# A change to a kernel

A Trainium2 kernel in raw Bass. Each change is traced through the code before it is run; then its result is given, and at the end why.

## The inputs

From the reference program:

~~~python
kernel_name = 'mk_gnn_preln_d2_gnn_r64_6399ad'
_drawn_inputs = setup_inputs
def setup_inputs(seed: int=0):
    np.random.seed(seed)
    _w = jnp.asarray
    def _rec_inputs():
        import jax
        import jax.numpy as jnp
        _gk = jax.random.key(seed)
        x = -0.0008691 + 1 * jax.random.normal(jax.random.fold_in(_gk, 1), (100000, 128), jnp.float32)
        _s = jax.random.randint(jax.random.fold_in(_gk, 2), (12500,), 0, 100000, jnp.int32)
        _d = jax.random.randint(jax.random.fold_in(_gk, 3), (12500,), 0, 100000, jnp.int32)
        _loop = jnp.arange(100000, dtype=jnp.int32)
        src = jnp.concatenate([_s, _d, _loop])
        dst = jnp.concatenate([_d, _s, _loop])
        _o = jnp.argsort(dst, stable=True)
        src = src[_o]
        dst = dst[_o]
        return (x, src, dst)
    x, src, dst = _rec_inputs()
    def _L0_gnn_setup():
        import jax, jax.numpy as jnp
        import numpy as np
        N = 10000
        E = 10000
        D_IN = 128
        D_OUT = 128
        key = jax.random.key(seed)
        k1, k2, k3, k4, k5, k6 = jax.random.split(key, 6)
        x = jax.random.normal(k1, (N, D_IN), dtype=jnp.float32)
        edge_index = jax.random.randint(k2, (2, E), 0, N, dtype=jnp.int64)
        s = 1.0 / np.sqrt(D_IN)
        W_self = jax.random.uniform(k3, (D_OUT, D_IN), jnp.float32, -s, s)
        b_self = jax.random.uniform(k4, (D_OUT,), jnp.float32, -s, s)
        W_neigh = jax.random.uniform(k5, (D_OUT, D_IN), jnp.float32, -s, s)
        b_neigh = jax.random.uniform(k6, (D_OUT,), jnp.float32, -s, s)
        return {'x': x, 'edge_index': edge_index, 'W_self': W_self, 'b_self': b_self, 'W_neigh': W_neigh, 'b_neigh': b_neigh}
    _L0_gnn_all = _L0_gnn_setup()
    _L0_gnn_in = {k: v for k, v in _L0_gnn_all.items() if k in ('W_self', 'b_self', 'W_neigh', 'b_neigh')}
    del _L0_gnn_all
    def _L1_gnn_setup():
        import jax, jax.numpy as jnp
        import numpy as np
        N_NODES = 100000
        N_EDGES = 9375
        D_FEAT = 128
        key = jax.random.key(seed)
        k1, k2 = jax.random.split(key)
        x = jax.random.normal(k1, (N_NODES, D_FEAT), dtype=jnp.float32)
        edge_index = jax.random.randint(k2, (2, N_EDGES), 0, N_NODES, dtype=jnp.int64)
        return {'x': x, 'edge_index': edge_index}
    _L1_gnn_all = _L1_gnn_setup()
    _L1_gnn_in = {k: v for k, v in _L1_gnn_all.items() if k in ()}
    del _L1_gnn_all
    return {'x': x, 'src': src, 'dst': dst, 'L0_gnn_W_self': _L0_gnn_in['W_self'], 'L0_gnn_b_self': _L0_gnn_in['b_self'], 'L0_gnn_W_neigh': _L0_gnn_in['W_neigh'], 'L0_gnn_b_neigh': _L0_gnn_in['b_neigh']}
def setup_inputs(seed=0):
    import zlib
    import numpy as np
    out = dict(_drawn_inputs(seed))
    spreads = {}
    factors = {}
    for name, (base, spread) in spreads.items():
        noise = np.random.default_rng([zlib.crc32(name.encode()), seed]).standard_normal(out[name].shape)
        drawn = base * np.exp(spread * noise) if base else spread * noise
        out[name] = jnp.asarray(drawn.astype(out[name].dtype))
    for name, factor in factors.items():
        out[name] = (out[name] * factor).astype(out[name].dtype)
    return out
~~~

## The kernel

This version passes the check below. Parts that the changes do not touch are left out, as marked.

~~~python
from contextlib import ExitStack
import concourse.bass as bass
from concourse import mybir
f32 = mybir.dt.float32
bf16 = mybir.dt.bfloat16
i32 = mybir.dt.int32
ALU = mybir.AluOpType
ACT = mybir.ActivationFunctionType
AX = mybir.AxisListType
P = 128
D = 128
BT = 8
GT = 4
PAIRS = BT // 2
ROWS = BT + PAIRS
DRAWS = 3
ROWS1 = BT + DRAWS
HALF = 32
XW = 132
SLOTS = 64
RING = (10, 8)
EARLY = 6
HR = (2, 4)
HT = 5
BANKS = 5
LOT = (5, 4)
LAG = (3, 2)
# ... lines 28 to 33 stand in the diff
SHIFT_AHEAD = 2
START_AHEAD = (1, 1, 1, 1, 2, 2, 2, 3, 3, 3)
EPS = 1e-5
SHIFT = 17
SAMPLE = 8
WIN = 208
LOOKED = 200
def padded_sizes(n, e):
    nodes = -(-n // (BT * P)) * (BT * P)
    edges = -(-e // P) * P
    assert edges - e <= nodes - n
    return nodes, edges, edges - e
def window_sizes(edges):
    per = -(-edges // (SAMPLE * P))
    return per, -(-(SAMPLE * P * per + WIN) // WIN) * WIN
def gnn(nc, x, src, dst, w_self, b_self, w_neigh, b_neigh, samples, pairs, out, loops):
    N, E = x.shape[0], src.shape[0]
    assert N < 1 << SHIFT and N % (BT * P) == 0 and dst.shape[0] == E + 1
    NB = N // (BT * P)
    NT = NB * BT
    ITERS = [(NB - GATHER_AHEAD - 1) // r for r in RING]
    ER = P
    EC = E // ER
    assert ER * EC == E
    TP = 112
    TB = NT // TP
    assert TP * TB == NT
    PER, REACH = window_sizes(E)
    LAST_SAMPLE = float(P * PER - 1)
    GROUP_BLOCKS = TP // BT
    COLS = GROUP_BLOCKS * PAIRS
    CHECKS = 8
    CUTS = (0, 6, 12)
    PRODUCTS = ((0, 1), (1, 2), (0, 2), (1, 0), (2, 1), (2, 0))
    LOOKUPS = (range(0, 2), range(2, TB))
    BEGIN = {2: 3, 3: 17, 4: 31, 5: 45, 6: 59}
    assert all(BEGIN[g] + 13 <= (GROUP_BLOCKS * g // LOT[0] - 1) * LOT[0] + LOT[0] - 1 - GATHER_AHEAD for g in BEGIN)
    RUNS_AT = 74
    MASK_AT, MOVE_AT, JOIN_AT = 73, 76, 84
    COUNT_AT, SUM_AT = 87, 90
    NO_LINK = float(1 << 26)
    TOP = float(P << SHIFT)
    NG = N // P
    def first(i, n):
        return isinstance(i, int) and i < n
    def place(l, turn, off):
        return turn * RING[l] + off, off % RING[l], turn + off // RING[l] + 1
    def landed(l, s, turn, off):
        before = 16 * PAIRS * len(range(s, NB, RING[0])) if l else 0
        return before + 16 * (PAIRS, DRAWS)[l] * place(l, turn, off)[2]
    def there(l, turn, off):
        return not isinstance(turn, int) or 0 <= turn * RING[l] + off < NB
    def due(k, ahead):
        return [i for i in range(NB) if i - min(ahead, (START_AHEAD + (ahead,) * NB)[i]) == k]
    def together(turn, off):
        if not there(1, turn, off):
            return 0
# ... lines 91 to 98 stand in the diff
        if l == 0:
            for off in range(-GATHER_AHEAD, NB + LAG[0]):
                step(0, off)
            return
        for off in range(-GATHER_AHEAD, RING[l]):
            step(0, off)
        with eng.Fori(1, ITERS[l]) as turn:
            for off in range(RING[l]):
                step(turn, off)
        for off in range(ITERS[l] * RING[l], NB + LAG[0]):
            step(0, off)
    def stores_before(l, turn, off):
        return turn * (RING[l] // HR[l]) + off // HR[l]
    def group_of(i):
        return min(i, NB - 1) // GROUP_BLOCKS
    def joins_at(k):
        return 1 if k == 2 else next((g for g in BEGIN if BEGIN[g] + 11 == k), None)
    def table_parts(table, banks):
        for k, (n0, n1) in enumerate(((0, 4 * GROUP_BLOCKS), (4 * GROUP_BLOCKS, NB))):
            for a in range(2):
                q = slice(SLOTS * a, SLOTS * a + SLOTS)
                yield (table[q, :, n0:n1].rearrange("p j n -> p n j"),
                       banks[k][q, 0:BT * (n1 - n0)].rearrange("p (n a j) -> p n a j", a=2, j=PAIRS)[:, :, a, :])
    def either(eng, fast, general):
        eng.wait_ge(s_flag, 1)
        with eng.If(eng.value_load(flag[0:1, 0:1], min_val=0, max_val=1)):
            fast()
        with eng.Else():
            general()
    x1_table = nc.dram_tensor("x1_table", (N, XW), f32, kind="Internal").ap()
    sum_out = nc.dram_tensor("sum_out", (N, XW), f32, kind="Internal").ap()
    sum_in = nc.dram_tensor("sum_in", (N, XW), f32, kind="Internal").ap()
    ctx = ExitStack()
    with ctx:
        def sb(name, shape, dt=f32):
            return ctx.enter_context(nc.sbuf_tensor(name, shape, dt))
        def ps(name, shape):
            return ctx.enter_context(nc.psum_tensor(name, shape, f32))
        def sem(name):
            return ctx.enter_context(nc.semaphore(name))
        ident = sb("ident", [P, P])
        ones = sb("ones", [P, P])
        halves = sb("halves", [P, 2], bf16)
        iota_n = sb("iota_n", [P, P])
        eps = sb("eps", [P, 1])
        wraw = sb("wraw", [P, 2, D])
        wsT = sb("wsT", [P, D])
        wnT = sb("wnT", [P, D])
        brow = sb("brow", [1, 2, D])
        bsum = sb("bsum", [1, 2, D])
        bpart = sb("bpart", [1, 3, GT, D], bf16)
        bias3 = sb("bias3", [P, GT * D], bf16)
        ones3 = sb("ones3", [P, P], bf16)
        parts1 = sb("parts1", [P, BT], bf16)
        es = sb("es", [ER, EC], i32)
        ed = sb("ed", [ER, EC], i32)
        S8 = sb("S8", [P, PER + 1], i32)
        S8f = sb("S8f", [P, PER + 1])
        next8 = sb("next8", [P, 1])
        start = sb("start", [TP, TB])
        end = sb("end", [TP, TB])
        cnt_in = sb("cnt_in", [TP, TB])
        seen = sb("seen", [TP, PER])
        ptr_f = sb("ptr_f", [TP, TB])
        ptr_i = sb("ptr_i", [TP, TB], i32)
        win = sb("win", [TP, TB, 2 * WIN], i32)
        mark = sb("mark", [TP, 3, LOOKED])
        wd = sb("wd", [TP, LOOKED])
        codes = sb("codes", [TP, TB, SLOTS])
        codes2 = sb("codes2", [TP, 2, SLOTS])
        codeT = sb("codeT", [P, PAIRS, GROUP_BLOCKS], i32)
        decoded = sb("decoded", [P, 4, PAIRS, GROUP_BLOCKS], i32)
        picked = sb("picked", [P, 3, PAIRS, GROUP_BLOCKS])
        fillrow = sb("fillrow", [P, PAIRS, NB])
        iota_2 = sb("iota_2", [P, PAIRS, P])
        dli = sb("dli", [TP, TB, SLOTS], i32)
        upto = sb("upto", [TP, TB, SLOTS])
# ... lines 176 to 180 left out
        SRC = sb("SRC", [P, PAIRS, NB + max(LOT)], i32)
        DL = sb("DL", [P, PAIRS, NB])
        DISL = sb("DISL", [P, PAIRS, NB])
        held = sb("held", [P, 3, PAIRS, NB])
        moved = sb("moved", [P, 3, PAIRS, NB])
        joint = sb("joint", [P, 2, NB])
        DL1 = sb("DL1", [P, PAIRS, NB])
        SRC1 = sb("SRC1", [P, DRAWS, NB + max(LOT)], i32)
        SLOT = ROWS * XW
        X = sb("X", [P, max(RING), SLOT])
        late = X[:, EARLY:max(RING), :].rearrange("p s c -> p (s c)")
        assert 3 * EC + 3 * NT <= (max(RING) - EARLY) * SLOT
# ... lines 193 to 195 left out
        IDX = sb("IDX", [P, max(RING), PAIRS], i32)
        ST = sb("ST", [P, max(RING), ROWS, 3])
        sd = sb("sd", [P, max(RING), ROWS])
        rstd = sb("rstd", [P, max(RING), ROWS])
        scale = sb("scale", [P, max(RING), ROWS])
        factor = sb("factor", [P, max(RING), ROWS])
        shift = sb("shift", [P, max(RING), ROWS])
        KEPT = (ROWS, DRAWS)
# ... lines 204 to 230 left out
        def got(s):
            return X[:, s, BT * XW:ROWS * XW].rearrange("p (k d) -> p k d", k=PAIRS)
# ... lines 233 to 273 left out
        s_part = sem("digit_cut")
# ... lines 275 to 278 left out
        s_found = sem("sample_rows_found")
# ... lines 280 to 283 left out
        s_facts = sem("edge_facts_ready")
        s_digits = sem("digits_ready")
# ... lines 286 to 303 left out
        x_loaded = [sem(f"x_loaded{s}") for s in range(max(RING))]
        gathered = [sem(f"gathered{s}") for s in range(max(RING))]
        stored = [[sem(f"stored{l}_{s}") for s in range(HR[l])] for l in range(2)]
        idx_staged = [sem(f"idx_staged{l}") for l in range(2)]
        idx_seen = [sem(f"idx_seen{l}") for l in range(2)]
# ... lines 309 to 314 left out
        row_scaled = sem("last_row_scaled")
        row_ready = sem("last_row_ready")
# ... lines 317 to 344 left out
        def _(sp):
# ... lines 346 to 364 left out
            def step(l, turn, off):
                old = off - LAG[l]
                if not there(l, turn, old):
# ... lines 368 to 373 left out
                if there(l, turn, old + RING[l]):
                    load(l, turn, old + RING[l])
                store(l, turn, old)
            for s in range(EARLY):
# ... lines 378 to 383 left out
            sp.wait_ge(s_found, 2)
            sp.wait_ge(s_facts, 2)
            sp.wait_ge(s_digits, 2 * len(CUTS))
            for s in range(EARLY, RING[0]):
# ... lines 388 to 399 left out
            for s in range(HR[0]):
                sp.wait_ge(stored[0][s], 16 * len(range(s, NB, HR[0])))
            def fast():
                for s in range(RING[1]):
                    load(1, 0, s)
                schedule(1, sp, lambda turn, off: step(1, turn, off))
                for s in range(HR[1]):
                    sp.wait_ge(stored[1][s], 16 * len(range(s, NB, HR[1])))
            def general():
                sp.wait_ge(g_clean, 1)
                for k, table in enumerate((sum_out, sum_in)):
                    with sp.Fori(0, NB) as i:
                        sp.dma_start(table[bass.ds(i * (BT * P), BT * P), :].rearrange("(p j) d -> p (j d)", p=P),
                                     g_zero).then_inc(g_zeroed, 16)
                    sp.wait_ge(g_zeroed, 16 * NB * (k + 1))
                for r, source, sums, target, w in ((2, x, sum_out, x1_table, XW), (4, x1_table, sum_in, out, D)):
                    sp.wait_ge(gs["put"][r - 1], 16 * EC)
                    def tile(n, r0):
                        v = D if r == 2 else XW
                        if not first(n, 1):
                            sp.wait_ge(gs["put"][r], 16 * n)
                        sp.dma_start(g_rows[:, 0:v], source[bass.ds(r0, P), 0:v]).then_inc(gs["got"][r], 16)
                        sp.dma_start(g_own, sums[bass.ds(r0, P), :]).then_inc(gs["got"][r], 16)
                        sp.dma_start(g_in, sum_in[bass.ds(r0, P), :]).then_inc(gs["got"][r], 16)
                        sp.wait_ge(gs["new"][r], n + 1)
                        sp.dma_start(target[bass.ds(r0, P), :], g_y[:, 0:w]).then_inc(gs["put"][r], 16)
                    tile(0, 0)
                    with sp.Fori(1, NG) as n:
                        tile(n, n * P)
                    sp.wait_ge(gs["put"][r], 16 * NG)
            either(sp, fast, general)
        @block.gpsimd
        def _(pool):
            nc.gpsimd.iota(starts, pattern=[[P, NT]], base=0, channel_multiplier=0,
                           allow_small_or_imprecise_dtypes=True).then_inc(s_const, 1)
            nc.gpsimd.iota(start[:, :], pattern=[[P * TP, TB]], base=0, channel_multiplier=P,
                           allow_small_or_imprecise_dtypes=True).then_inc(s_const, 1)
            nc.gpsimd.iota(S8f[:, PER:PER + 1], pattern=[[0, 1]], base=0, channel_multiplier=PER,
                           allow_small_or_imprecise_dtypes=True).then_inc(s_const, 1)
            nc.gpsimd.memset(ident[:, :], 0.0).then_inc(s_const, 1)
            pool.wait_ge(s_const, 4)
            nc.gpsimd.affine_select(out=ident[:, :], in_=ident[:, :], compare_op=ALU.not_equal, fill=1.0,
                                    base=0, pattern=[[-1, P]], channel_multiplier=1).then_inc(s_const, 1)
            nc.gpsimd.iota(iota_n[:, :], pattern=[[1, P]], base=0, channel_multiplier=0,
                           allow_small_or_imprecise_dtypes=True).then_inc(s_const, 1)
            nc.gpsimd.iota(fillrow[:, :, :], pattern=[[2, PAIRS], [BT * P, NB]], base=0, channel_multiplier=BT,
                           allow_small_or_imprecise_dtypes=True).then_inc(s_const, 1)
            def window(b):
                nc.gpsimd.indirect_dma_start(
                    win[:, b, :], None, pairs.rearrange("(r c) -> r c", c=2 * WIN),
                    bass.IndirectOffsetOnAxis(ap=ptr_i[:, b:b + 1], axis=1)).then_inc(s_win[b], 16)
            pool.wait_ge(s_ptr, 1)
            for b in LOOKUPS[0]:
                window(b)
            pool.wait_ge(s_ptr, len(LOOKUPS))
            for b in range(len(LOOKUPS[0]), TB):
                window(b)
            nc.gpsimd.iota(iota_2[:, 0:DRAWS, :], pattern=[[0, DRAWS], [1, P]], base=0, channel_multiplier=0,
                           allow_small_or_imprecise_dtypes=True).then_inc(s_const, 1)
            nc.gpsimd.iota(iota_2[:, DRAWS:PAIRS, :], pattern=[[0, 1], [1, P]], base=P, channel_multiplier=0,
                           allow_small_or_imprecise_dtypes=True).then_inc(s_const, 1)
            pool.wait_ge(s_pad, 1)
            def stage(l, turn, off):
                i, s, _ = place(l, turn, off)
                n = min(LOT[l], NB - i) if isinstance(i, int) else LOT[l]
                if not first(i, RING[l]):
                    pool.wait_ge(st_ready[l], i - RING[l] + LOT[l])
                    pool.sem_inc(idx_seen[l], 1)
                if l == 0:
                    pool.wait_ge(s_tab, group_of(i + n - 1) + 1)
                    pool.sem_inc(idx_seen[l], 1)
                nc.gpsimd.tensor_copy(IDX[:, s:s + n, 0:(PAIRS, DRAWS)[l]],
                                      (SRC, SRC1)[l][:, :, bass.ds(i, n)].rearrange("p k b -> p b k")
                                      ).then_inc(idx_staged[l], 1)
            def may_gather(l, turn, off):
                i, s, _ = place(l, turn, off)
                if not first(i, RING[l]):
                    pool.wait_ge(h_ready[l], 2 * (i - RING[l]) + 2)
                    pool.sem_inc(idx_seen[l], 1)
# ... lines 479 to 486 stand in the diff
            def last_row1(turn, off):
                i, s, _ = place(1, turn, off)
                r = ROWS1 - 1
                pool.wait_ge(norm_ready[1], lots(turn, off))
                pool.sem_inc(idx_seen[1], 1)
                if not first(i, HR[1]):
                    pool.wait_ge(agg_ready, i - HR[1] + 1)
                    pool.sem_inc(idx_seen[1], 1)
                h = H[1][:, off % HR[1], DRAWS - 1, :]
                nc.gpsimd.tensor_scalar(h, row(1, s, r), scale[:, s, r:r + 1], shift[:, s, r:r + 1],
                                        ALU.mult, ALU.add).then_inc(row_scaled, 1)
                pool.wait_ge(row_scaled, pool_rows(turn, off))
                pool.sem_inc(idx_seen[1], 1)
                nc.gpsimd.tensor_scalar(h, h, 0.0, None, ALU.max).then_inc(row_ready, 1)
            def last_row(turn, off):
                i, s, _ = place(0, turn, off)
                r = ROWS - 1
                pool.wait_ge(norm_ready[0], i + 1)
                pool.sem_inc(idx_seen[0], 1)
                if not first(i, HR[0]):
                    pool.wait_ge(aT_ps, i - HR[0] + 1)
                    pool.sem_inc(idx_seen[0], 1)
# ... lines 509 to 515 stand in the diff
                i, s, _ = place(1, turn, off)
                for k in range(n):
                    _, q, uses = place(1, turn, off + k)
                    pool.wait_ge(x_loaded[q], (uses + len(range(q, NB, RING[0]))) * 16)
                    pool.sem_inc(idx_seen[1], 1)
                    pool.wait_ge(gathered[q], landed(1, q, turn, off + k))
                    pool.sem_inc(idx_seen[1], 1)
                if not first(i, RING[1]):
                    pool.wait_ge(scale_made, lots(turn, off) - RING[1] // 2)
                    pool.sem_inc(idx_seen[1], 1)
                of_own = X[:, s:s + n, 0:BT * XW].rearrange("p n (j d) -> p n j d", j=BT)[:, :, :, D]
                of_got = X[:, s:s + n, BT * XW:ROWS * XW].rearrange("p n (k d) -> p n k d", k=PAIRS)[:, :, 0:DRAWS, D]
                nc.gpsimd.tensor_tensor(factor[:, s:s + n, 0:BT], of_own, of_own, ALU.mult)
                nc.gpsimd.tensor_tensor(factor[:, s:s + n, BT:ROWS1], of_got,
# ... lines 530 to 536 stand in the diff
                        pool.wait_ge(s_tab1, 2)
                        pool.sem_inc(idx_seen[1], 1)
                    factors(turn, off + 2, together(turn, off + 2))
                if l == 1 and there(l, turn, off + 1) and by_pool(off + 1):
                    last_row1(turn, off + 1)
                gathers(l, turn, off + GATHER_AHEAD)
            def gathers(l, turn, off):
                i, s, _ = place(l, turn, off)
                if there(l, turn, off + 1) and (off + 1) % LOT[l] == 0 and not (first(turn, 1) and off < 0):
                    stage(l, turn, off + 1)
                if not there(l, turn, off):
                    return
                may_gather(l, turn, off)
                table, w = ((x, D), (x1_table, XW))[l]
                for k in range((PAIRS, DRAWS)[l]):
                    nc.gpsimd.indirect_dma_start(
                        got(s)[:, k, 0:w], None, table,
                        bass.IndirectOffsetOnAxis(ap=IDX[:, s, k:k + 1], axis=0)).then_inc(gathered[s], 16)
            stage(0, 0, 0)
            schedule(0, pool, lambda turn, off: step(0, turn, off))
            def fast():
                for s in range(HR[0]):
                    pool.wait_ge(stored[0][s], 16 * len(range(s, NB, HR[0])))
                pool.wait_ge(s_tab1, 1)
                stage(1, 0, 0)
                schedule(1, pool, lambda turn, off: step(1, turn, off))
            def general():
                pool.wait_ge(g_zeroed, 16 * 2 * NB)
                for r, table, sums in ((0, x, sum_out), (1, None, sum_in), (3, x1_table, sum_in)):
                    if r == 3:
                        pool.wait_ge(gs["put"][2], 16 * NG)
                    def lot(c):
                        pool.wait_ge(gs["idx"][r], c + 1)
                        pool.sem_inc(idx_seen[0], 1)
                        if table is not None:
                            w = D if r == 0 else XW
                            nc.gpsimd.indirect_dma_start(
                                g_rows[0:ER, 0:w], None, table,
                                bass.IndirectOffsetOnAxis(ap=g_idx[0:ER, 1:2], axis=0)).then_inc(gs["got"][r], 16)
                        if not first(c, 1):
                            pool.wait_ge(gs["put"][r], 16 * c)
                            pool.sem_inc(idx_seen[0], 1)
                        nc.gpsimd.indirect_dma_start(
                            g_acc[0:ER, :], None, sums,
                            bass.IndirectOffsetOnAxis(ap=g_idx[0:ER, 0:1], axis=0)).then_inc(gs["old"][r], 16)
                        pool.wait_ge(gs["new"][r], c + 1)
                        pool.sem_inc(idx_seen[0], 1)
                        nc.gpsimd.indirect_dma_start(
                            sums, bass.IndirectOffsetOnAxis(ap=g_idx[0:ER, 0:1], axis=0),
                            g_new[0:ER, :], None).then_inc(gs["put"][r], 16)
                    lot(0)
                    with pool.Fori(1, EC) as c:
                        lot(c)
                    pool.wait_ge(gs["put"][r], 16 * EC)
            either(pool, fast, general)
        @block.scalar
        def _(act):
            def digit(n):
                act.wait_ge(s_part, n + 1)
                nc.scalar.activation(digits[:, n // 3, n % 3, 0:EC], part[:, n % 2, :], ACT.Copy, bias=1.0
                                     ).then_inc(s_digits, 1)
            def take_codes(g):
                act.wait_ge(s_codeT, g + 1)
                if g > 0:
                    act.wait_ge(s_tab, g)
                for a in range(2):
                    q = slice(SLOTS * a, SLOTS * a + SLOTS)
                    last = nc.scalar.activation(codeT[q, :, :].rearrange("p j n -> p n j"),
                                                turned(g)[q, :].rearrange("p (n a j) -> p n a j", a=2, j=PAIRS)[:, :, a, :],
                                                ACT.Copy, bias=TOP, scale=-1.0)
                last.then_inc(s_coded, 1)
            act.wait_ge(s_wT, 2)
            nc.scalar.copy(wsT[:, :], p_O[2][:, 0:D])
            nc.scalar.copy(wnT[:, :], p_O[2][:, D:2 * D]).then_inc(s_wcopied, 1)
            digit(0)
            digit(1)
            take_codes(0)
            for n in range(2, 2 * len(CUTS)):
                digit(n)
            def root0(turn, off):
                i, s, _ = place(0, turn, off)
                act.wait_ge(st_ready[0], i + 1)
                nc.scalar.activation(sd[:, s, :], ST[:, s, :, 2], ACT.Sqrt, bias=eps[:, 0:1], scale=1.0 / D
                                     ).then_inc(sd_ready[0], 1)
            def roots1(turn, off, n):
                i, s, _ = place(1, turn, off)
                act.wait_ge(st_ready[1], i + n)
                nc.scalar.activation(sd[:, s:s + n, 0:ROWS1], ST[:, s:s + n, 0:ROWS1, 2], ACT.Sqrt, bias=eps[:, 0:1],
                                     scale=1.0 / D).then_inc(sd_ready[1], 1)
            def normalise(l, turn, off, rows):
                i, s, _ = place(l, turn, off)
                y = off % HR[l]
                if rows[0] == 0:
                    act.wait_ge(norm_ready[l], lots(turn, off) if l else i + 1)
                    if not first(i, HR[l]):
                        act.wait_ge((aT_ps, agg_ready)[l], i - HR[l] + 1)
                        if l == 1:
                            act.wait_ge(y_ready, i - HR[1] + 1)
                if l == 1 and first(i, HR[1]) and i == HR[1] - 1:
                    act.wait_ge(s_disT, 2)
                for r in rows:
                    if l == 0:
                        o = H[0][:, y, r, :]
                    elif r >= BT:
                        o = H[1][:, y, r - BT, :]
                    else:
                        o = outs1[y][r % 2][:, P * (r // 2):P * (r // 2) + P]
                    last = nc.scalar.activation(o, row(l, s, r), ACT.Relu,
                                                bias=shift[:, s, r:r + 1], scale=scale[:, s, r:r + 1])
                    if r == BT - 1 or r == rows[-1] and r > BT:
                        last.then_inc(h_ready[l], 1)
            def spill_h(turn, off, g):
                i, _, _ = place(0, turn, off)
                act.wait_ge(hT_ps, 2 * i + g + 1)
                if not first(i, HT):
                    act.wait_ge(prod_ready[g], i - HT + 1)
                nc.scalar.copy(hT[:, off % HT, g, :], p_T[g][:, :]).then_inc(hT_sb, 1)
            def spill_a(turn, off, g):
                i, _, _ = place(0, turn, off)
                act.wait_ge(aT_ps, i + 1)
                nc.scalar.copy(aT[:, off % 2, g, :], p_T[g][:, :]).then_inc(aT_sb, 1)
            def dis(turn, off):
                i, _, _ = place(0, turn, off)
                act.wait_ge(counts_read, i + 1)
                if not first(i, HR[0]):
                    act.wait_ge(stored[0][off % HR[0]], stores_before(0, turn, off) * 16)
                nc.scalar.activation(made(0, off % HR[0])[:, :, D].rearrange("p (g j) -> p g j", g=2),
                                     rc[:, off % HT, :].rearrange("p (j g) -> p g j", g=2), ACT.Sqrt
                                     ).then_inc(dis_ready, 1)
            def step0(turn, off):
                starting = off < len(START_AHEAD)
                if not starting:
                    for i in due(off, ROOT_AHEAD):
                        root0(turn, i)
                if there(0, turn, off):
                    spill_h(turn, off, 0)
                    spill_h(turn, off, 1)
                if there(0, turn, off - 3):
                    dis(turn, off - 3)
                if starting:
                    for i in due(off, ROOT_AHEAD):
                        root0(turn, i)
                if there(0, turn, off + 1):
                    normalise(0, turn, off + 1, range(0, MID if joins_at(off) is None else CODES_AFTER))
                if joins_at(off) is not None:
                    take_codes(joins_at(off))
                    normalise(0, turn, off + 1, range(CODES_AFTER, MID))
                if off == RUNS_AT + 4:
                    act.wait_ge(s_runs, 1)
                    nc.scalar.activation(roots[:, :, :], upto[:, :, :], ACT.Sqrt, bias=ones[0:TP, 0:1]).then_inc(s_roots, 1)
                if there(0, turn, off):
# ... lines 688 to 694 stand in the diff
                if together(turn, off + 2):
                    roots1(turn, off + 2, together(turn, off + 2))
                if there(1, turn, off + 1):
                    normalise(1, turn, off + 1, range(MID1, ROWS1 - by_pool(off + 1)))
            schedule(0, act, step0)
            act.wait_ge(s_disT, 1)
            for o, i in table_parts(DISL, banks_dis):
                last = nc.scalar.copy(o, i)
            last.then_inc(s_disl, 1)
            def fast():
                act.wait_ge(s_disl, 1)
                for to, of, j in moves():
                    act.dma_start(moved[to, 2, slot_of(of), :], DISL[of, j, :]).then_inc(s_moved, 16)
                schedule(1, act, step1)
            def general():
                for r, n in ((0, EC), (2, NG), (3, EC)):
                    def root_of(c):
                        act.wait_ge(gs["var"][r], c + 1)
                        nc.scalar.activation(g_sd, g_mv[:, 1:2], ACT.Sqrt, bias=eps[:, 0:1]).then_inc(gs["sd"][r], 1)
                        if r == 2:
                            act.wait_ge(gs["diag"][r], c + 1)
                            nc.scalar.activation(g_c[:, 2:3], g_c[:, 1:2], ACT.Sqrt).then_inc(gs["keys"][r], 1)
                    root_of(0)
                    with act.Fori(1, n) as c:
                        root_of(c)
            either(act, fast, general)
        @block.tensor
        def _(pe):
            def turn_codes(g):
                pe.wait_ge(s_codes, g + 1)
                if g > 0:
                    pe.wait_ge(s_coded, g)
                nc.tensor.transpose(turned(g), codes2[:, :, :].rearrange("p a b -> p (a b)"), ident[0:TP, 0:TP]
                                    ).then_inc(s_codeT, 1)
            pe.wait_ge(s_const, 5)
            pe.wait_ge(s_w, 64)
            nc.tensor.transpose(p_O[2][:, 0:D], wraw[:, 0, :], ident[:, :]).then_inc(s_wT, 1)
            nc.tensor.transpose(p_O[2][:, D:2 * D], wraw[:, 1, :], ident[:, :]).then_inc(s_wT, 1)
            pe.wait_ge(s_hot, 1)
            for b in range(TB):
                last = nc.tensor.matmul(found(b), hot[:, TP * b:TP * b + TP], S8f[:, :], start=True, stop=True)
                if b in (LOOKUPS[0][-1], TB - 1):
                    last.then_inc(s_found, 1)
            turn_codes(0)
            pe.wait_ge(s_facts, 2)
            pe.wait_ge(s_digits, 2 * len(CUTS))
            pairs_of = [(facts[:, 0, :], None), (facts[:, 1, :], facts[:, 2, :])]
            pairs_of += [(digits[:, 0, f, :], digits[:, 1, g, :]) for f, g in PRODUCTS]
            for m, (left, right) in enumerate(pairs_of):
                for c in range(0, PADDED, P):
                    other = ones3[:, :] if right is None else right[:, c:c + P]
                    last = nc.tensor.matmul(product(m), left[:, c:c + P], other, start=(c == 0), stop=(c == PADDED - P))
            last.then_inc(s_prod, 1)
            pe.wait_ge(s_wcopied, 1)
            pe.wait_ge(s_bias, 48)
            def transpose_h(turn, off, g):
                i, _, _ = place(0, turn, off)
                if not first(i, 1):
                    pe.wait_ge(aT_sb, 2 * i + g - 1)
                for j in range(GT):
                    last = nc.tensor.matmul(p_T[g][:, P * j:P * j + P], H[0][:, off % HR[0], GT * g + j, :], ident[:, :],
                                            start=(j == 0), stop=False, is_transpose=True, skip_group_check=True)
                last.then_inc(hT_ps, 1)
            def aggregate(turn, off):
# ... lines 759 to 765 stand in the diff
                if not first(i, 1):
                    pe.wait_ge(counts_read, i)
                if joins is not None:
                    turn_codes(joins)
                if off == SUM_AT:
                    pe.wait_ge(s_sums, 1)
                    nc.tensor.matmul(p_c[0:1, TP:TP + 2 * CHECKS], ones[:, 0:1], checks[:, :, :].rearrange("p a b -> p (a b)"),
                                     start=True, stop=True).then_inc(s_total, 1)
                for j in range(GT):
                    for g in range(2):
                        q = slice(SLOTS * g, SLOTS * g + SLOTS)
                        nc.tensor.matmul(p_T[g][:, P * j:P * j + P], H[0][q, p, BT + j, :], SEL[0][q, p, j, :],
                                         start=False, stop=(j == GT - 1), skip_group_check=True)
                if joins is not None:
                    pe.wait_ge(s_coded, joins + 1)
                if off == SUM_AT:
                    pe.wait_ge(s_total_read, 1)
                for j in range(PAIRS):
                    c = 2 * j
                    nc.tensor.matmul(p_c[:, c:c + 2], SEL_high[:, p, j, :, 1], halves[:, :], start=(j == 0), stop=False,
                                     skip_group_check=True)
                last = nc.tensor.matmul(p_c[:, 0:BT], ones3[:, :], parts1[:, :], start=False, stop=True,
                                        skip_group_check=True)
                last.then_inc(aT_ps, 1)
            def neighbours(turn, off, g):
                i, _, _ = place(0, turn, off)
                back, used = divmod(g + 1, 2)
                if not first(i, 3 - back):
                    pe.wait_ge(prod_used[used], i - 2 + back)
                if off == 1 and g == 1:
                    pe.wait_ge(s_prod_read, 1)
                pe.wait_ge(aT_sb, 2 * i + g + 1)
                for j in range(GT):
                    c = slice(P * j, P * j + P)
                    last = nc.tensor.matmul(out0(off, g)[:, c], aT[:, off % 2, g, c], wnT[:, :],
                                            start=(j == 0), stop=False, skip_group_check=True)
                last.then_inc(n_ready[g], 1)
            def selves(turn, off, g):
                i, _, _ = place(0, turn, off)
                pe.wait_ge(n_scaled[g], i + 1)
                nc.tensor.matmul(out0(off, g)[:, :], ones3[:, :], bias3[:, :], start=False, stop=False,
                                 skip_group_check=True)
                for j in range(GT):
                    c = slice(P * j, P * j + P)
                    last = nc.tensor.matmul(out0(off, g)[:, c], hT[:, off % HT, g, c], wsT[:, :],
                                            start=False, stop=(j == GT - 1), skip_group_check=True)
                last.then_inc(prod_ready[g], 1)
            def step0(turn, off):
                this, last, before = (there(0, turn, off - k) for k in range(3))
                if this:
                    pe.wait_ge(h_ready[0], 2 * place(0, turn, off)[0] + 1)
                    transpose_h(turn, off, 0)
                    transpose_h(turn, off, 1)
                if last:
                    neighbours(turn, off - 1, 0)
                if before:
                    selves(turn, off - 2, 0)
                if this:
                    aggregate(turn, off)
                if last:
                    neighbours(turn, off - 1, 1)
                if off == NB:
                    pe.wait_ge(s_dis2, 1)
                    pe.wait_ge(prod_used[1], NB - 2)
                    pe.wait_ge(counts_read, NB)
                    for b in range(TB):
                        c = TP * (b % 4)
                        turned_dis = nc.tensor.transpose(banks_dis[b // 4][:, c:c + TP],
                                                         dis2[:, b, :, :].rearrange("p a b -> p (a b)"), ident[0:TP, 0:TP])
                    turned_dis.then_inc(s_disT, 1)
                if before:
                    selves(turn, off - 2, 1)
            def step1(turn, off):
                i, _, _ = place(1, turn, off)
                this, last = there(1, turn, off), there(1, turn, off - 1)
                if this:
                    if by_pool(off):
                        pe.wait_ge(row_ready, pool_rows(turn, off))
# ... lines 844 to 869 left out
            def general():
                for g in range(2):
                    pe.wait_ge(prod_used[g], NB)
# ... lines 873 to 904 left out
        def _(dve):
# ... lines 906 to 917 left out
            V.memset(of_edges[:, :, EC:PADDED], 0.0).then_inc(s_facts, 1)
# ... lines 919 to 927 left out
            def point(n):
                c = slice(LOOKUPS[n][0], LOOKUPS[n][-1] + 1)
                dve.wait_ge(s_found, n + 1)
# ... lines 931 to 942 left out
            def cut_digit(n):
                e, k = divmod(n, len(CUTS))
                if n >= 2:
                    dve.wait_ge(s_digits, n - 1)
                V.tensor_scalar(part[:, n % 2, :], (es, ed)[e][:, :], CUTS[k], 63, ALU.arith_shift_right,
                                ALU.bitwise_and).then_inc(s_part, 1)
            def compare_edges():
                V.tensor_tensor(facts[:, 0, 0:EC], ed[:, :], en[:, :], ALU.is_gt)
                V.tensor_tensor(facts[:, 1, 0:EC], ed[:, :], en[:, :], ALU.not_equal)
                V.tensor_tensor(facts[:, 2, 0:EC], ed[:, :], es[:, :], ALU.is_equal).then_inc(s_facts, 1)
# ... lines 953 to 993 left out
            def hold_links():
# ... lines 995 to 997 left out
                V.tensor_tensor(held[:, 1, :, :], SRC[:, :, 0:NB], held[:, 2, :, :], ALU.mult).then_inc(s_held, 1)
            def join_links(part_of):
# ... lines 1000 to 1007 left out
                if part_of == 1:
# ... lines 1009 to 1012 left out
                    V.tensor_tensor(SRC1[:, :, 0:NB], moved[:, 1, 0:DRAWS, :], held[:, 2, 0:DRAWS, :], ALU.add
# ... lines 1014 to 1144 left out
            V.memset(SRC1[:, :, NB:], 0)
            V.memset(SRC[:, :, NB:], 0).then_inc(s_pad, 1)
            for n in range(3, 2 * len(CUTS)):
# ... lines 1148 to 1160 left out
            def stats(l, turn, off):
                i, s, uses = place(l, turn, off)
                if l == 1:
                    uses = uses + len(range(s, NB, RING[0]))
                dve.wait_ge(x_loaded[s], uses * 16)
                for r in range(0, ROWS, 2):
# ... lines 1167 to 1228 left out
            def finish1(turn, off, g):
                i, s, _ = place(1, turn, off)
                y = off % HR[1]
                if g == 0:
                    if first(i, HR[1]):
                        for k in range(HR[0]):
                            dve.wait_ge(stored[0][k], 16 * len(range(k, NB, HR[0])))
# ... lines 1236 to 1242 left out
            def step0(turn, off):
                this, last, before = (there(0, turn, off - k) for k in range(1, 4))
# ... lines 1245 to 1264 left out
                if there(0, turn, off + 1):
# ... lines 1266 to 1271 left out
            def step1(turn, off):
                if there(1, turn, off + 3):
                    stats(1, turn, off + 3)
                n = together(turn, off + 2)
                if there(1, turn, off - 2):
# ... lines 1277 to 1279 left out
                if there(1, turn, off + 1):
# ... lines 1281 to 1284 left out
                if there(1, turn, off - 2):
# ... lines 1286 to 1291 left out
            def general():
# ... lines 1293 to 1310 left out
                def norm(r, c, rows, by):
                    V_ = slice(0, rows)
                    then(V.bn_stats(g_st[V_, :], g_rows[V_, 0:D]))
                    dve.sem_inc(g_clean, 1)
# ... lines 1315 to 1340 left out
                def tile(r, n):
# ... lines 1342 to 1350 left out
                    dve.sem_inc(gs["msg"][r], 1)
# ... lines 1352 to 1410 left out
~~~

## The check

Each version is built for the chip and then run in the instruction-level simulator with its race detector on. The run must end, and the outputs must be finite and agree with the reference within bounds. A version can fail by a data race, a semaphore race, a deadlock, NaN or inf, wrong values, a read of memory that it has not written, or a refusal by the build. The simulator fills memory that was never written with NaN and refuses most reads of bytes that still belong to an earlier tile.

## Change 1, to the kernel above

~~~diff
--- before.py
+++ after.py
@@ -28,6 +28,7 @@
 MID = 8
 MID1 = 6
 CODES_AFTER = 3
+FIRST_ROWS = 6
 GATHER_AHEAD = 6
 STATS_AHEAD = 4
 ROOT_AHEAD = 3
@@ -91,8 +92,10 @@
         return 1 if first(place(1, turn, off)[0], 2) else 2 * (off % 2 == 0)
     def by_pool(off):
         return off % 2 == 1
+    def own_rows(i):
+        return len(range(FIRST_ROWS, i + 1))
     def pool_rows(turn, off):
-        return NB + turn * (RING[1] // 2) + (off + 1) // 2
+        return own_rows(NB - 1) + turn * (RING[1] // 2) + (off + 1) // 2
     def lots(turn, off):
         return 1 if first(place(1, turn, off)[0], 1) else turn * (RING[1] // 2) + off // 2 + 2
     def schedule(l, eng, step):
@@ -479,8 +482,8 @@
                     if l == 1 and by_pool(off):
                         pool.wait_ge(row_ready, pool_rows(turn, off) - RING[1] // 2)
                         pool.sem_inc(idx_seen[1], 1)
-                    if l == 0:
-                        pool.wait_ge(row_ready, i - RING[0] + 1)
+                    if l == 0 and own_rows(i - RING[0]):
+                        pool.wait_ge(row_ready, own_rows(i - RING[0]))
                         pool.sem_inc(idx_seen[0], 1)
                 pool.wait_ge(idx_staged[l], turn * (RING[l] // LOT[l]) + off // LOT[l] + 1)
                 pool.sem_inc(idx_seen[l], 1)
@@ -509,7 +512,7 @@
                 h = H[0][:, off % HR[0], r, :]
                 nc.gpsimd.tensor_scalar(h, row(0, s, r), scale[:, s, r:r + 1], shift[:, s, r:r + 1],
                                         ALU.mult, ALU.add).then_inc(row_scaled, 1)
-                pool.wait_ge(row_scaled, i + 1)
+                pool.wait_ge(row_scaled, own_rows(i))
                 pool.sem_inc(idx_seen[0], 1)
                 nc.gpsimd.tensor_scalar(h, h, 0.0, None, ALU.max).then_inc(row_ready, 1)
             def factors(turn, off, n):
@@ -530,7 +533,7 @@
                                         moved[:, 2, 0:DRAWS, bass.ds(i, n)].rearrange("p k b -> p b k"), ALU.mult
                                         ).then_inc(factored, 1)
             def step(l, turn, off):
-                if l == 0 and there(l, turn, off + 1):
+                if l == 0 and there(l, turn, off + 1) and own_rows(off + 1):
                     last_row(turn, off + 1)
                 if l == 1 and together(turn, off + 2):
                     if first(place(1, turn, off + 2)[0], 1):
@@ -688,7 +691,7 @@
                     spill_a(turn, off, 0)
                     spill_a(turn, off, 1)
                 if there(0, turn, off + 1):
-                    normalise(0, turn, off + 1, range(MID, ROWS - 1))
+                    normalise(0, turn, off + 1, range(MID, ROWS if not own_rows(off + 1) else ROWS - 1))
             def step1(turn, off):
                 if there(1, turn, off + 1):
                     normalise(1, turn, off + 1, range(0, MID1))
@@ -759,7 +762,8 @@
                 i, _, _ = place(0, turn, off)
                 p = off % HR[0]
                 pe.wait_ge(h_ready[0], 2 * i + 2)
-                pe.wait_ge(row_ready, i + 1)
+                if own_rows(i):
+                    pe.wait_ge(row_ready, own_rows(i))
                 pe.wait_ge(sel_ready[0], i + 1)
                 pe.wait_ge(hT_sb, 2 * i + 2)
                 joins = joins_at(off)
~~~

### Trace

1. The hunks, in order.
- `FIRST_ROWS = 6`, a new constant.
- `own_rows(i) = len(range(6, i + 1))`; `pool_rows` takes base `own_rows(NB - 1)` in place of `NB`. This touches waits on `row_ready` and `row_scaled` in layer 1.
- `may_gather`, layer 0: wait on `row_ready` for reuse of slots of `X`.
- `last_row`: wait on `row_scaled`.
- Pool `step`: `last_row` is skipped for tiles 0 to 5, with its waits on `norm_ready[0]` and `aT_ps`.
- Scalar `step0`: rows 8 to 11 for tiles 0 to 5, else 8 to 10; writes `H[0]` row 11 and reads `X`, `scale`, `shift`.
- PE `aggregate`: wait on `row_ready`.

2. Counts. N is padded to 100352, so NB = 98. `own_rows` gives 0 for i = 0..5, 1 for 6, 2 for 7 and 92 for 97. `last_row(6)` increments `row_scaled` to 1 and waits for `own_rows(6)` = 1. Tile 50 waits 45, tile 97 waits 92. Layer 1 at turn 0, off 1 waits 92 + 0 + 1 = 93, which is the next increment. Off 3 waits 94; turn 1, off 1 waits 92 + 4 + 1 = 97, after off 1, 3, 5, 7 gave 93 to 96. The counts close on both semaphores.

3. Types. `own_rows` needs Python integers. Layer 0's `schedule` is unrolled with turn 0, so `place` gives an integer. At off = -6 the range is empty. In `may_gather` the test `l == 0 and own_rows(...)` shields the register index of layer 1. No build fault here.

4. Does `h_ready[0]` still get two increments per tile? Rows 0..7 increment at r = 7. With `range(8, 12)`, `r == rows[-1] and r > BT` holds at r = 11 only. At a join, rows 0..2 give none and rows 3..7 give one. Thus 2 per tile, and the second now follows row 11. PE's `pe.wait_ge(h_ready[0], 2 * i + 2)` covers the row for tiles 0 to 5, and `row_ready >= own_rows(i)` covers it from tile 6 on.

5. `H[0]` reuse. The scalar engine's first part for tile i waits `aT_ps >= i - 1`, so row 11 of tile 2 follows the aggregation of tile 0. Pool's first row, tile 6, waits `aT_ps >= 5`, which means tile 4 has been aggregated, and tile 4 used the same buffer 0. The line `pool.wait_ge(aT_ps, i - HR[0] + 1)` closes the change of writer.

6. `X` reuse by gathers. For tile 10, `h_ready[0] >= 2` means tile 0's row 11 has been read by the scalar engine. For tile 15 the wait is 12, again past row 11 of tile 5. Tile 16 also waits `row_ready >= own_rows(6)` = 1, which is tile 6. Reuse between tiles is ordered.

7. The operands of the new ACTIVATE: row 11 in `X`, a [128,1] scale and bias, output `H[0][:, y, 11, :]`. The same function serves rows 8 to 10. The arithmetic is relu(scale*x + shift), as on Pool. `norm_ready[0] >= i + 1`, waited at row 0, is the wait Pool used for the same data.

8. What did the removed Pool waits order besides row 11? `last_row(0)` ran at step off = -1 and `last_row(1)` at off = 0, each waiting on `norm_ready[0]`. The gather for tile 6 is issued at off = 0, after both. Now nothing in steps -1 to 4 waits on `norm_ready[0]`.

9. Does the first fill of slots 6 to 9 need that order? `late = X[:, EARLY:max(RING), :]` lays setup scratch over these slots. SP guards its own loads there: `sp.wait_ge(s_found, 2)`, `sp.wait_ge(s_facts, 2)`, `sp.wait_ge(s_digits, 2 * len(CUTS))` before `for s in range(EARLY, RING[0])`. The scratch size is 3 * EC + 3 * NT = 3 * 977 + 3 * 784 = 5283 words of 4 * 12 * 132 = 6336. Arrays of EC columns outside the printed `sb` lists are `en` (one) and `part` (two), which make up 3 * EC. The naming lines are left out, but SP's wait for six `s_digits` fits only a scratch that the digit reads use.

10. Which bytes does a gather write? `got(s)` starts at 8 * 132 = 1056 in a slot and ends at 1584. In `late`: slot 6 is 1056..1584, slot 7 is 2640..3168, slot 8 is 4224..4752. The gaps between them are 1056 words. `part`, 2 * 977 = 1954 words if contiguous, meets at least one of these ranges at any offset within 0..5283. The w = 128 columns per row leave only 4-word holes.

11. What orders those gathers now? For tile 6, `may_gather` skips the `not first(i, RING[l])` branch and waits only `idx_staged`, Pool's own semaphore. `stage(5)`, at gather index 4, waits `s_tab >= group_of(9) + 1` = 1. Before that Pool waited `s_pad >= 1`. `stage(10)` waits `st_ready[0] >= 5`, but at gather index 9, after the gathers of tiles 6, 7 and 8 have been issued.

12. Do `s_pad` and `s_tab >= 1` imply that `part` is free? The DVE code has `V.memset(SRC[:, :, NB:], 0).then_inc(s_pad, 1)` and only then `for n in range(3, 2 * len(CUTS))`, the remaining digit cuts. So `s_pad` precedes the cuts 3 to 5. The scalar engine runs digit(0), digit(1), `take_codes(0)`, then digits 2 to 5. The first table needs only `take_codes(0)`, which comes before digits 2 to 5 in that queue. Even if `s_tab` were raised after cut 5, cut 5 waits `s_digits >= 4`, leaving the reads of digits 4 and 5 open. The increment line of `s_tab` is left out, yet neither position closes it by itself.

13. Why was it ordered before? `norm_ready[0] >= 1` follows `sd_ready[0]`, raised by `root0` on the scalar engine, which is strict FIFO per the Trainium skill's TensorE page, after digit(5). DVE's cuts also precede its normalisation in program order. `last_row` therefore kept Pool from gathering into scratch still in use. That chain starts only at `last_row(6)` now, at step off = 5.

14. Consequence: an indirect DMA into slots 6 to 8 against DVE writes and scalar reads of `part` (and perhaps `en`), with no semaphore between. If the overlap is real in time, digits or rows go wrong; the detector should report it earlier.

15. Weighing. The row counts, the handover of row 11 and the `H[0]` reuse close. No added wait forms a cycle. The fault met first is the unordered gather into the scratch overlay of slots 6 to 8; the reservation is the unseen layout and the unseen waits before `s_tab`. A data race is forecast.

Verdict before the run: it fails with a data race (chance of passing: 17 in 100).

### Result

The version failed with a data race.

~~~text
RaceCondition: Single-core race (core 0)
WRITE(X) without proper synchronization with prior op READ(X) which is Activation instruction #9, but this WRITE is only synchronized with Activation instructions through #6. The current op is SDMA packets on SWDGE queue 0 (qPoolDynamic) engines 0,1,2,3,4,5,6,7,8,9,10,11,12,13,14,15 (#31 on engine 0).
Prior Instruction I-4309 : ACT Activation wait:S[digit_cut]>=5 out=[dt.bfloat16@area_set+4096:[[18560, 128], [1, 977]]] in=[dt.int32@X_set+10481:[[15840, 128], [1, 977]], 1, 1, 0] func=ActivationFunctionType.Copy  update:S[digits_ready]++1
Current Instruction I-957 :  PL DMACopy out=[dt.float32@X_set+10560:[[15840, 128], [1, 128]]] in=[dt.float32@in_x_set:[[128, 100352], [1, 128]], dt.int32@IDX_set+24:[[40, 128], [1, 1]], R[Pool_last_index_955]] queue=qPoolDynamic mode=Copy oob_is_err=True cce_op=AluOpType.bypass single_packet=False ant_dge_precooked=False  update:S[gathered6]+=16
~~~

## Trying a fix

Step 14 found it. `S[digit_cut]>=5` marks `digit(4)`, reading `part` from X+10481 through 11457; `S[gathered6]` marks tile 6's gather at X+10560. Pool lacks the three waits step 9 quotes from SP; once before tile 6 in `may_gather`, they cover slots 6 to 9.

~~~diff
--- before.py
+++ after.py
@@ -477,4 +477,11 @@
             def may_gather(l, turn, off):
                 i, s, _ = place(l, turn, off)
+                if l == 0 and i == EARLY:
+                    pool.wait_ge(s_found, 2)
+                    pool.sem_inc(idx_seen[0], 1)
+                    pool.wait_ge(s_facts, 2)
+                    pool.sem_inc(idx_seen[0], 1)
+                    pool.wait_ge(s_digits, 2 * len(CUTS))
+                    pool.sem_inc(idx_seen[0], 1)
                 if not first(i, RING[l]):
                     pool.wait_ge(h_ready[l], 2 * (i - RING[l]) + 2)
~~~

All six digit reads end before Pool issues tile 6's gather, and Pool's queue carries that order to tiles 7 to 9. A deadlock is unlikely: SP takes the same waits before loading tile 6, and gathers 0 to 5 are already issued. The three extra increments of `idx_seen[0]` meet no printed wait on it. A remaining risk is a left-out line that relied on another of the removed Pool waits. Chance of passing: 88 in 100.

The patched version passed the check.

The run confirms that the three waits close the race and deadlock nothing; the patched version was not run on a chip. It cures the fault. `s_digits` orders the reported read; no run tested each wait by itself, and `s_found` looks implied, since `take_codes(0)` follows those matmuls. Tiles 6 to 8 no longer gather before the sixth digit read. The row handover stays.

## Why change 1 failed

The rule, from the Trainium skill's overview, is that different engines sharing memory synchronize only through semaphores. A DMA's first write into a ring slot that overlays setup scratch must therefore be ordered after every earlier scratch access to the bytes that it writes. Before the change `last_row(0)` gave that order as a side effect, through `norm_ready[0]`; the lines that raise `norm_ready[0]` are left out, and that the kernel before the change passed agrees with this. A chip could be harmed too: the gather could overwrite cut digits not yet read. How often timing lets that happen was not measured.

The trace in hindsight. The forecast was right. Step 12 decided it, after step 8 found the lost wait: `take_codes(0)` precedes digits 2 to 5.

Step 14 is too wide in "slots 6 to 8 against DVE writes and scalar reads of `part`". With `part` at word 977 of `late`, its 1954 words likely end at 2931. They meet the ranges from 1056 in slot 6 and 2640 in slot 7, but not 4224 in slot 8. Its "perhaps `en`" likely falls too: 977 words in front of `part` end before 1056.

Steps 9 and 10 rested on left-out naming lines; the message settles that `part` overlays slot 6. Step 12 left the increment of `s_tab` open; the message shows that Pool's waits did not cover the later digit read.

The patched version adds to Pool the guard that step 9 quotes from SP.

To carry over. When work moves off a queue, list each wait that goes with it and check what later work on that queue relied on it, for example the first writes into a ring slot that overlays setup scratch.
